# A change to a kernel

A Trainium2 kernel in Tile. Each change is traced through the code before it is run; then its result is given, and at the end why.

## The inputs

From the reference program:

~~~python
kernel_name = 'mk_adj_preln_d2_adj_128_641b36'
def setup_inputs(seed: int = 0):
    np.random.seed(seed)
    _w = jnp.asarray
    def _rec_inputs():
        import jax
        import jax.numpy as jnp
        _gk = jax.random.key(seed)
        x = -0.003407 + 1.001 * jax.random.normal(jax.random.fold_in(_gk, 1), (3327, 128), jnp.float32)
        _a = jax.random.bernoulli(jax.random.fold_in(_gk, 2), 0.00961827, (3327, 3327))
        _a = jnp.logical_or(_a, jnp.swapaxes(_a, -1, -2))
        _a = jnp.logical_or(_a, jnp.eye(3327, dtype=bool))
        _af = _a.astype(jnp.float32)
        _af = _af * jax.random.uniform(jax.random.fold_in(_gk, 3), (3327, 3327), jnp.float32, 0.05, 1)
        adj = _af
        return x, adj
    x, adj = _rec_inputs()
    def _L0_gnn_setup():
        import jax, jax.numpy as jnp
        import numpy as np
        N = 1024
        IN_DIM = 128
        OUT_DIM = 128
        HEADS = 4
        def _gatv2_head(x, A_shape, w1, w2, a, Wlin):
            x1 = x @ w1
            x2 = x @ w2
            E = jax.nn.leaky_relu(x1[:, None, :] + x2[None, :, :], negative_slope=0.01)
            s = E @ a
            s = jnp.tanh(s / 8.0) * 8.0
            s = jnp.exp(s) * A_shape
            s = s / jnp.sum(s, axis=-1, keepdims=True)
            out = s @ x @ Wlin.T
            return jax.nn.leaky_relu(out, negative_slope=0.01)
        key = jax.random.key(seed)
        ks = jax.random.split(key, 7)
        x = jax.random.normal(ks[0], (N, IN_DIM), dtype=jnp.float32)
        A_shape = jax.random.uniform(ks[1], (N, N), dtype=jnp.float32)
        w1 = jax.random.normal(ks[2], (HEADS, IN_DIM, OUT_DIM), dtype=jnp.float32)
        w2 = jax.random.normal(ks[3], (HEADS, IN_DIM, OUT_DIM), dtype=jnp.float32)
        a = jax.random.normal(ks[4], (HEADS, OUT_DIM), dtype=jnp.float32)
        Wlin = jax.random.normal(ks[5], (HEADS, OUT_DIM, IN_DIM), dtype=jnp.float32) * (1.0 / np.sqrt(IN_DIM))
        w = jax.random.normal(ks[6], (OUT_DIM * HEADS, OUT_DIM), dtype=jnp.float32)
        return {'x': x, 'A_shape': A_shape, 'w1': w1, 'w2': w2, 'a': a, 'Wlin': Wlin, 'w': w}
    _L0_gnn_all = _L0_gnn_setup()
    _L0_gnn_in = {k: v for k, v in _L0_gnn_all.items() if k in ('w1', 'w2', 'a', 'Wlin', 'w', )}
    del _L0_gnn_all
    def _L1_gnn_setup():
        import jax, jax.numpy as jnp
        import numpy as np
        N = 8192
        IN_DIM = 128
        OUT_DIM = 128
        EDGE_P = 0.002
        key = jax.random.key(seed)
        k1, k2, k3, k4 = jax.random.split(key, 4)
        H = jax.random.normal(k1, (N, IN_DIM), dtype=jnp.float32)
        A = (jax.random.uniform(k2, (N, N)) < EDGE_P).astype(jnp.float32)
        limit = np.sqrt(6.0 / (IN_DIM + OUT_DIM)).astype(np.float32)
        W = jax.random.uniform(k3, (OUT_DIM, IN_DIM), minval=-limit, maxval=limit, dtype=jnp.float32)
        bound = 1.0 / np.sqrt(IN_DIM)
        b = jax.random.uniform(k4, (OUT_DIM,), minval=-bound, maxval=bound, dtype=jnp.float32)
        return {'H': H, 'A': A, 'W': W, 'b': b}
    _L1_gnn_all = _L1_gnn_setup()
    _L1_gnn_in = {k: v for k, v in _L1_gnn_all.items() if k in ('W', 'b', )}
    del _L1_gnn_all
    return {
        "x": x,
        "adj": adj,
        "L0_gnn_w1": _L0_gnn_in["w1"],
        "L0_gnn_w2": _L0_gnn_in["w2"],
        "L0_gnn_a": _L0_gnn_in["a"],
        "L0_gnn_Wlin": _L0_gnn_in["Wlin"],
        "L0_gnn_w": _L0_gnn_in["w"],
        "L1_gnn_W": _L1_gnn_in["W"],
        "L1_gnn_b": _L1_gnn_in["b"],
    }
~~~

## The kernel

This version passes the check below. Parts that the changes do not touch are left out, as marked.

~~~python
from contextlib import ExitStack
import concourse.bass as bass
import concourse.tile as tile
from concourse import mybir
from concourse.bass import ds
from concourse.masks import make_identity
from concourse._compat import with_exitstack
F32 = mybir.dt.float32
AF = mybir.ActivationFunctionType
OP = mybir.AluOpType
AX = mybir.AxisListType
PSUM = bass.MemoryType.PSUM
P = 128
# ... lines 14 to 16 left out
BANK = 512
def _inv_sqrt(nc, pool, out, v):
# ... lines 19 to 26 left out
    nc.vector.tensor_scalar(q, q, -0.5, 1.5, op0=OP.mult, op1=OP.add)
    nc.vector.tensor_mul(out, r, q)
def _norm_relu(nc, pool, out, x):
    _, nb, d = x.shape
    big = [P, nb, d]
    tot = pool.tile([P, nb], F32, name="ln_tot")
    nc.vector.tensor_reduce(tot, x, AX.X, OP.add)
    mean = pool.tile([P, nb], F32, name="ln_mean")
    nc.vector.tensor_scalar(mean, tot, 1.0 / d, None, op0=OP.mult)
    nc.vector.tensor_sub(out, x, mean[:, :, None].to_broadcast(big))
    sq = pool.tile(big, F32, name="ln_sq")
    nc.scalar.activation(sq, out, AF.Square)
    sqs = pool.tile([P, nb], F32, name="ln_sqs")
    nc.vector.tensor_reduce(sqs, sq, AX.X, OP.add)
    var = pool.tile([P, nb], F32, name="ln_var")
    nc.vector.tensor_scalar(var, sqs, 1.0 / d, EPS, op0=OP.mult, op1=OP.add)
    rstd = pool.tile([P, nb], F32, name="ln_rstd")
    _inv_sqrt(nc, pool, rstd, var)
    nc.vector.scalar_tensor_tensor(out, out, 0.0, rstd[:, :, None].to_broadcast(big), op0=OP.max, op1=OP.mult)
# ... lines 46 to 48 left out
EXTRA = 40
HALF = 64
OVT = 3
FOUND = 2
FEAT = 64
BODY = 648
ROW = FEAT + BODY + FEAT
PROJ = 133
COLS = 645
WIDE = 712
WORK = 133
def _dense_layer0(tc, nc, x, adj, w1, w2, a, wlin, w, x_sb, ident):
    NP, D = x.shape
    H = w1.shape[0]
    NB = NP // P
    BIG = [P, NB, D]
    parts, at = [], 0
    while at < NP:
        width = 2 * BANK if NP - at > 3 * BANK else NP - at
        parts.append((at, width))
        at += width
# ... lines 70 to 73 left out
    with ExitStack() as l0:
        res = l0.enter_context(tc.tile_pool(name="d_res", bufs=1))
        h_sb = res.tile(BIG, F32, name="d_h")
        hT = res.tile([P, NP], F32, name="d_hT")
        x2T = res.tile([P, H, NP], F32, name="d_x2T")
        w1_sb = res.tile([P, H, D], F32, name="d_w1")
        wlinT = res.tile([P, H, D], F32, name="d_wlinT")
        w_sb = res.tile([P, H, D], F32, name="d_w")
        aT = res.tile([P, H], F32, name="d_aT")
        lin = res.tile([P, H, P], F32, name="d_lin")
        sel = res.tile([P, H, 63], F32, name="d_sel")
        nc.scalar.dma_start(w1_sb, w1.rearrange("h k d -> k h d"))
        nc.scalar.dma_start(w_sb, w.rearrange("(h k) d -> k h d", k=P))
        with tc.tile_pool(name="d_pre", bufs=1) as pre, tc.tile_pool(
            name="d_pre_ps", bufs=4, space=PSUM
        ) as pre_ps:
# ... lines 90 to 96 left out
            for h in range(H):
                nc.tensor.transpose(pt[:, h, :], wlin_sb[:, h, :], ident)
            nc.vector.tensor_copy(wlinT, pt)
            pt = pre_ps.tile([P, H, P], F32, name="d_pre_t")
            nc.tensor.transpose(pt[:, 1, :H], a_sb, ident[:H, :H])
            nc.vector.tensor_copy(aT, pt[:, 1, :H])
            nc.vector.tensor_scalar(lin, aT[:, :, None].to_broadcast([P, H, P]), SLOPE, None, op0=OP.mult)
            nc.vector.memset(sel, 0.0)
            nc.vector.tensor_scalar(sel[:, :, 31], aT, 1.0 - SLOPE, None, op0=OP.mult)
            _norm_relu(nc, pre, h_sb, x_sb)
            for b0 in range(0, NB, 4):
                n = min(4, NB - b0)
                pt = pre_ps.tile([P, 4, P], F32, name="d_pre_t")
                for k in range(n):
                    nc.tensor.transpose(pt[:, k, :], h_sb[:, b0 + k, :], ident)
                nc.vector.tensor_copy(hT[:, b0 * P:(b0 + n) * P], pt[:, :n, :].rearrange("p a b -> p (a b)"))
                for h in range(H):
                    px = pre_ps.tile([P, BANK], F32, name="d_pre_x")
                    nc.tensor.matmul(px[:, :n * P], w2_sb[:, h, :], hT[:, b0 * P:(b0 + n) * P], start=True, stop=True)
                    nc.scalar.copy(x2T[:, h, b0 * P:(b0 + n) * P], px[:, :n * P])
# ... lines 117 to 124 left out
        with tc.For_i(0, NB, 1) as ib:
            adjb = blk.tile([P, NP], F32, name="d_adjb")
# ... lines 127 to 138 left out
            nc.vector.tensor_scalar(bias, pp[:, :H], SLOPE / CAP, None, op0=OP.mult)
            outT = blk.tile([P, H, P], F32, name="d_outT")
            for h in range(H):
                s = spool.tile([P, NP], F32, name="d_s")
                for c0, width in parts:
                    chunks = [(o, min(BANK, width - o)) for o in range(0, width, BANK)]
                    ps = ps_sc.tile([P, 3, BANK], F32, name="d_ps")
                    for c, (o, n) in enumerate(chunks):
                        nc.tensor.matmul(ps[:, c, :n], lin[:, h, :], x2T[:, h, c0 + o:c0 + o + n], start=True, stop=False)
                    for m in range(32):
                        rs = []
                        for g in range(4):
                            r = rpool.tile([P, 3 * BANK - 256], F32, name="d_r")
                            rs.append(r)
                            u = x1T[:, h, 32 * g + m:32 * g + m + 1]
                            src = x2T[:, h, c0:c0 + width]
                            if g == 1:
                                nc.scalar.activation(r[:, :width], src, AF.Relu, bias=u, scale=1.0)
                            else:
                                nc.vector.tensor_scalar(r[:, :width], src, u, 0.0, op0=OP.add, op1=OP.max)
                        for c, (o, n) in enumerate(chunks):
                            for g in range(4):
                                nc.tensor.matmul(
                                    ps[32 * g:32 * g + 32, c, :n],
                                    sel[:, h, 31 - m:63 - m],
                                    rs[g][:, o:o + n],
# ... lines 165 to 167 left out
                    for c, (o, n) in enumerate(chunks):
                        nc.scalar.activation(s[:, c0 + o:c0 + o + n], ps[:, c, :n], AF.Tanh,
                                             bias=bias[:, h:h + 1], scale=1.0 / CAP)
                nc.scalar.activation(s, s, AF.Exp, scale=CAP)
                tot = tpool.tile([P, 1], F32, name="d_tot")
                nc.vector.scalar_tensor_tensor(s, s, 1.0, adjb, op0=OP.mult, op1=OP.mult, accum_out=tot)
# ... lines 174 to 176 left out
                for j0 in range(0, NB, 4):
                    n = min(4, NB - j0)
                    pt = ps_tr.tile([P, 4, P], F32, name="d_tr")
                    for k in range(n):
                        nc.tensor.transpose(pt[:, k, :], s[:, (j0 + k) * P:(j0 + k + 1) * P], ident)
# ... lines 182 to 190 left out
                nc.vector.tensor_scalar(o1, po[:, 0, :], inv, None, op0=OP.mult)
                o2 = tpool.tile([P, P], F32, name="d_o2")
                nc.vector.scalar_tensor_tensor(o2, o1, SLOPE, o1, op0=OP.mult, op1=OP.max)
                pq = ps_tr.tile([P, 4, P], F32, name="d_tr")
                nc.tensor.transpose(pq[:, 0, :], o2, ident)
# ... lines 196 to 200 left out
def _sparse_layers(tc, nc, x, adj, w1, w2, a, wlin, w, gw, gb, gb_sb, gwT, x_sb, dinv, flag, ident, out):
    NP, D = x.shape
    H = w1.shape[0]
    NB = NP // P
    BIG = [P, NB, D]
    SEG = NP // 64
    NT = 32
    NG = 9
    WT = 8
    NW = NT // WT
    LATE = 1
    with ExitStack() as l0:
        res = l0.enter_context(tc.tile_pool(name="res", bufs=1))
        dram = l0.enter_context(tc.tile_pool(name="dram", bufs=1, space=bass.MemoryType.DRAM))
        tables = [dram.tile([(NP + 1) * ROW], F32, name=f"table{k}") for k in range(2)]
        hT_d = dram.tile([P, NP], F32, name="hT_d")
        xn_d = dram.tile([NP, D], F32, name="xn_d")
        part1_d = dram.tile([D, NP], F32, name="part1_d")
        part2_d = dram.tile([D, NP], F32, name="part2_d")
        NS = -(-NB // 4)
        TURN = NP * P + HALF
        AT_d = dram.tile([NB * TURN], F32, name="AT_d")
# ... lines 223 to 232 stand in the diff
        hoff = res.tile([P, 2], F32, name="hoff")
        lower = res.tile([P, P], F32, name="lower")
        first = res.tile([P, 16], F32, name="first")
        rowid = res.tile([P, 1], F32, name="rowid")
        pa = l0.enter_context(tc.tile_pool(name="pa", bufs=1))
        pb = l0.enter_context(tc.tile_pool(name="pb", bufs=2))
        pat = l0.enter_context(tc.tile_pool(name="pat", bufs=3))
        ph = l0.enter_context(tc.tile_pool(name="ph", bufs=2))
        pr = l0.enter_context(tc.tile_pool(name="pr", bufs=2))
        pv = l0.enter_context(tc.tile_pool(name="pv", bufs=1))
        pe_ = l0.enter_context(tc.tile_pool(name="pe", bufs=1))
        ps_tr = l0.enter_context(tc.tile_pool(name="ps_tr", bufs=2, space=PSUM))
        ps_z = l0.enter_context(tc.tile_pool(name="ps_z", bufs=2, space=PSUM))
        ps_s = l0.enter_context(tc.tile_pool(name="ps_s", bufs=1, space=PSUM))
        ps_a = l0.enter_context(tc.tile_pool(name="ps_a", bufs=1, space=PSUM))
        ones = pv.tile([P, D], F32, name="xn")
# ... lines 249 to 262 stand in the diff
        nc.gpsimd.affine_select(tmask, tmask, [[8, 16]], OP.is_ge, 0.0, base=7, channel_multiplier=-1)
        nc.gpsimd.affine_select(qmask, ones[:, :8], [[-16, 8]], OP.is_ge, 0.0, base=0, channel_multiplier=1)
# ... lines 265 to 270 stand in the diff
            return ps_tr.tile([P, 4, P], F32, name="tr").rearrange("p a b -> p (a b)")
        def inv_root(y, v):
            n = v.shape[1]
            yi, vi = y.bitcast(mybir.dt.int32), v.bitcast(mybir.dt.int32)
            nc.vector.tensor_scalar(yi, vi, 1, None, op0=OP.arith_shift_right)
            nc.vector.tensor_scalar(yi, yi, -1.0, float(0x5F3759DF), op0=OP.mult, op1=OP.add)
            yield
            q = pb.tile([P, n], F32, name="q")
            for _ in range(3):
                nc.vector.tensor_mul(q, y, y)
                nc.vector.scalar_tensor_tensor(q, q, -0.5, v, op0=OP.mult, op1=OP.mult)
                nc.vector.scalar_tensor_tensor(y, q, 1.5, y, op0=OP.add, op1=OP.mult)
                yield
        def finished(b):
            return max(0, 4 * (b // 4) - 2)
        def load(b):
            blks[b].adjb = pa.tile([P, NP], F32, name="adjb")
            nc.sync.dma_start(blks[b].adjb, adj[b * P:(b + 1) * P, :])
        def prep(b, k):
            adjb = blks[b].adjb
            csum = pb.tile([P, 6], F32, name="csum")
            sums = [4]
            deg = pb.tile([P, 1], F32, name="deg")
            yield
            def tables_step(j0):
                n = min(4, NB - j0)
                pt = ps_tr.tile([P, 4, P], F32, name="tr")
                for q in range(n):
                    nc.tensor.transpose(pt[:, q, :], adjb[:, (j0 + q) * P:(j0 + q + 1) * P], ident)
                at = pat.tile([P, 4, P], F32, name="at") if b else blks[0].at[j0 // 4 % 4]
                nc.scalar.copy(at[:, :n, :], pt[:, :n, :])
                at0 = b * TURN + j0 * P * P
                eng = nc.scalar if b else nc.sync
                eng.dma_start(AT_d[at0:at0 + n * P * P].rearrange("(b p c) -> p b c", p=P, c=P), at[:, :n, :])
                js = range(min(n, finished(b) - j0))
                if len(js):
                    known.append(known_step(j0, js, at))
            def known_step(j0, js, at):
                assert all(blks[j0 + q].closed for q in js)
                pq = bank()
                for q in js:
                    nc.tensor.matmul(pq[:, :P], x_sb[:, j0 + q, :], at[:, q, :], start=(q == 0), stop=(q == js[-1]))
                yield
                if j0 == 0:
                    k.part1 = pb.tile([P, P], F32, name="part1", bufs=1)
                    nc.scalar.copy(k.part1, pq[:, :P])
# ... lines 317 to 321 left out
            def known_on():
                known[:] = [f for f in known if next(f, "end") != "end"]
            SOME = 8 + 4 * 32
            cand = pb.tile([P, 2, SOME + 4 * 32], F32, name="cand", bufs=1)
# ... lines 326 to 332 left out
            part = NP // 4
            for sgm in range(64):
                if sgm % 32 == 0:
                    codes = pa.tile([P, 2, part], mybir.dt.uint16, name="codes")
                    for i in range(2):
                        c0 = (sgm // 16 + i) * part
                        nc.vector.scalar_tensor_tensor(codes[:, i], adjb[:, c0:c0 + part], 0.0, code[:, c0:c0 + part],
                                                       op0=OP.not_equal, op1=OP.mult, accum_out=csum[:, sgm // 16 + i:sgm // 16 + i + 1])
                        lo, hi = max(c0, b * P), min(c0 + part, (b + 1) * P)
                        if lo < hi:
                            diag = pb.tile([P, P], F32, name="lq", bufs=1)[:, :hi - lo]
                            mine = codes[:, i, lo - c0:hi - c0]
                            nc.vector.scalar_tensor_tensor(diag, mine, -1.0, ident[:, lo - b * P:hi - b * P], op0=OP.mult, op1=OP.mult,
                                                           accum_out=csum[:, sums[0]:sums[0] + 1])
                            nc.vector.tensor_tensor(mine, mine, diag, OP.add)
# ... lines 348 to 358 left out
                    tables_step(tab_at)
                    tab_at += 4
            while tab_at < NB or known:
                known_on()
                if tab_at < NB:
                    tables_step(tab_at)
                    tab_at += 4
                yield
            k.turned = True
            if b:
                k.hTb = pb.tile([P, P], F32, name="hTb")
                nc.sync.dma_start(k.hTb, hT_d[:, b * P:(b + 1) * P])
            hTb = k.hTb
# ... lines 372 to 378 stand in the diff
                top = lists[:, 8 * r:8 * r + 8]
                nc.vector.max(top, flat)
                yield
                if 8 * r + 8 < 2 * SLOTS + EXTRA:
                    nc.vector.match_replace(out=flat, in_to_replace=top, in_values=flat, imm_value=0.0)
                yield
            for r in range(SLOTS // 4):
                yield from select(r)
            lq = pb.tile([P, 4, 8, 16], F32, name="lq", bufs=1)
            nc.vector.tensor_tensor(lq, modsel.rearrange("p (q s) -> p q s", q=8)[:, None].to_broadcast([P, 4, 8, 16]),
                                    lists[:, :64].rearrange("p (c s) -> p c s", c=4)[:, :, None, :].to_broadcast([P, 4, 8, 16]), OP.mult)
            yield
            yield
            yield
            pm = bank()
            for c in range(4):
                nc.tensor.matmul(pm[:, 16 * c:16 * c + 16], lq[:, c].rearrange("p q s -> p (q s)"), tmask, start=True, stop=True)
            yield
            idx = pb.tile([P, NW, 16], mybir.dt.int32, name="idx")
# ... lines 398 to 407 stand in the diff
            dv = pb.tile([P, 3], F32, name="dv", bufs=4)
            nc.vector.tensor_scalar(dv[:, 1:2], deg, 1.0, 1e-30, op0=OP.add, op1=OP.max)
            nc.vector.tensor_scalar(dv[:, 2:], deg, 1.0, 0.0, op0=OP.add, op1=OP.is_gt)
            k.dv = dv
            yield
            ext = lists[:, 64:]
            some = pb.tile([P, EXTRA], F32, name="some")
            cnt = pb.tile([P, 1], F32, name="cnt")
# ... lines 416 to 421 stand in the diff
            nc.tensor.matmul(pm[:, :1], lower, cnt, start=True, stop=True)
            yield
            nc.vector.tensor_sub(ext[:, 40:41], hoff[:, :1], pm[:, :1])
            end = pb.tile([P, 1], F32, name="end")
            nc.vector.tensor_sub(end, ext[:, 40:41], cnt)
            yield
            lsum = pb.tile([P, 1], F32, name="lsum")
            nc.vector.tensor_reduce(lsum, lists[:, :64 + EXTRA], AX.X, OP.add)
            miss = pb.tile([P, 1], F32, name="miss")
            nc.vector.tensor_reduce(miss, csum[:, :sums[0]], AX.X, OP.add)
            nc.vector.tensor_tensor(miss, lsum, miss, OP.not_equal)
            nc.vector.tensor_add(flag, flag, miss)
# ... lines 434 to 471 stand in the diff
            yield
            pm = bank()
            nc.tensor.matmul(pm, hTb, w1_sb.rearrange("p h d -> p (h d)"), start=True, stop=True)
            x1b = pb.tile([P, H * D], F32, name="x1b")
            nc.scalar.copy(x1b, pm)
            yield
            pm = bank()
            for h in range(H):
                nc.tensor.matmul(pm[:, h * P:(h + 1) * P], w1_sb[:, h, :], hTb, start=True, stop=True)
            x1n = pb.tile([P, H, P], F32, name="x1n")
            nc.scalar.activation(x1n, pm[:, :H * P].rearrange("p (h i) -> p h i", h=H), AF.Copy, scale=-1.0)
            pmx = pb.tile([P, 16, H], F32, name="pmx")
            nc.vector.tensor_tensor(pmx, tmask[:, :, None].to_broadcast([P, 16, H]),
                                    p_all[:, b, None, :H].to_broadcast([P, 16, H]), OP.mult)
            yield
            yield
            pm = bank()
            nc.tensor.matmul(pm[:, :16 * H], modsel, pmx.rearrange("p t h -> p (t h)"), start=True, stop=True)
            pex = pb.tile([P, 16, H], F32, name="pex")
            nc.scalar.copy(pex, pm[:, :16 * H].rearrange("p (t h) -> p t h", h=H))
            k.x1b, k.x1n, k.pex = x1b, x1n, pex
            yield
        def rows_in():
            state["turn"] += 1
            return pgs[state["turn"] % 4].tile([P, WT, WIDE], F32, name="g")
        def gather(b, hb, w):
            k = blks[b]
            tab = tables[b % 2].rearrange("(r u) -> r u", u=1)
            if w == NW:
                if b + hb == 0:
                    state["over"] = pe_.tile([P, OVT, WIDE], F32, name="ge")
                    nc.vector.memset(state["over"][HALF:, FOUND:], 0.0)
                g, n, at = state["over"], FOUND, k.idxo[:, hb]
                rows = b * P + HALF * hb
                c0, n0 = (0, FEAT + COLS) if hb == 0 else (FEAT, BODY + FEAT)
# ... lines 507 to 520 stand in the diff
            assert blks[b].turned
            tab, of = tables[b % 2], AT_d[b * TURN:(b + 1) * TURN]
            nc.sync.dma_start(tab[FEAT + BODY:FEAT + BODY + NP * ROW].rearrange("(p r c) -> p r c", p=P, c=ROW)[:, :, :2 * FEAT],
# ... lines 524 to 530 stand in the diff
            for hp in range(2):
                z = ps_z.tile([P, 2, BANK], F32, name="z")
# ... lines 533 to 542 stand in the diff
                        slot()
# ... lines 544 to 549 stand in the diff
                                            k.x1n[:, 2 * hp:2 * hp + 2, r0:r0 + 32, None].to_broadcast([P, 2, 32, 16]), OP.max)
# ... lines 551 to 562 stand in the diff
            f0 = k.f0[hb]
            nt, nk, nm = (WT, 4, 2) if w < NW else (OVT, OVT, 1)
            ssb = ph.tile([P, BANK], F32, name="ssb", bufs=1)
            nc.scalar.copy(ssb[:, :nk * P], s[:, :nk * P])
# ... lines 567 to 573 stand in the diff
            for q in range(nk):
                nc.tensor.transpose(pt[:, q, :], ssb[:, q * P:(q + 1) * P], ident)
            yield
            sc = pb.tile([P, WT, H], F32, name="sc")
            nc.vector.tensor_tensor(sc[:, :nt].rearrange("p (m k) h -> p m k h", m=nm),
                                    pt.rearrange("p k (h m) -> p m k h", m=32)[:, :nm, :nk],
                                    g[:, :, f0 + D:f0 + D + H].rearrange("p (m k) h -> p m k h", m=nm), OP.add)
            nc.vector.tensor_add(sc[:, :nt], sc[:, :nt], k.pex[:, 8 * hb:8 * hb + 8] if w < NW else
                                 k.ex[:, OVT * hb:OVT * hb + OVT, 42:42 + H])
            yield
            yield
            th = pb.tile([P, WT, H], F32, name="th")
            nc.scalar.activation(th[:, :nt], sc[:, :nt], AF.Tanh, scale=1.0 / CAP)
            pe = pb.tile([P, WT, H], F32, name="pe")
            nc.scalar.activation(pe[:, :nt], th[:, :nt], AF.Exp, scale=CAP)
            yield
            yield
            if w == 0:
                k.ag = ps_a.tile([P, 2, 256], F32, name="ag")
            ag = k.ag
            if w < NW:
                wt = pv.tile([P, WT, H, 8], F32, name="wt", bufs=2)
                nc.vector.tensor_tensor(wt, pe[:, :, :, None].to_broadcast([P, WT, H, 8]),
                                        wq[:, :, None, :].to_broadcast([P, WT, H, 8]), OP.mult)
# ... lines 598 to 602 left out
                for t in range(WT):
                    u, cg = t // 4, t % 4
                    nc.tensor.matmul(ag[32 * cg:32 * cg + 32, u, :WORK], wt[:, t].rearrange("p h q -> p (h q)"),
                                     g[:, t, f0:f0 + WORK], start=(w == 0 and t < 4), stop=False, skip_group_check=True)
                allow("g")
                return
            am = pb.tile([P, OVT, HALF], F32, name="am", bufs=1)
            wo = pv.tile([P, OVT, 8, H, 8], F32, name="wo")
            for t in range(OVT):
                nc.vector.scalar_tensor_tensor(am[:, t, :], code[:, :HALF], k.ex[:, OVT * hb + t, 41:42], g[:, t, BODY * hb:BODY * hb + HALF],
                                               op0=OP.is_equal, op1=OP.mult)
                nc.vector.tensor_tensor(wo[:, t], pe[:, t, None, :, None].to_broadcast([P, 8, H, 8]),
                                        am[:, t].rearrange("p (g q) -> p g q", q=8)[:, :, None, :].to_broadcast([P, 8, H, 8]), OP.mult)
                yield
            yield
            yield
            yield
# ... lines 620 to 627 stand in the diff
            ag, b = k.ag, k.b
            yield
            rec = pv.tile([P, 2], F32, name="rec")
            nc.vector.reciprocal(rec, ag[:, :, WORK - 1])
            yield
            yield
            agn = pv.tile([P, 2, D], F32, name="agn")
            for u in range(2):
                nc.scalar.activation(agn[:, u, :], ag[:, u, :D], AF.Copy, scale=rec[:, u:u + 1])
            yield
            yield
            yield
            pt = ps_tr.tile([P, 4, P], F32, name="tr")
            for u in range(2):
                nc.tensor.transpose(pt[:, u, :], agn[:, u, :], ident)
            if hb == 0:
                k.agT = pv.tile([P, 16, H, 8], F32, name="agT")
            nc.scalar.copy(k.agT[:, 8 * hb:8 * hb + 8].rearrange("p t h q -> p (t h q)"), pt[:, :2].rearrange("p a b -> p (a b)"))
# ... lines 646 to 654 left out
            nc.scalar.copy(outT, po)
            yield
            nc.vector.scalar_tensor_tensor(outT, outT, SLOPE, outT, op0=OP.mult, op1=OP.max)
# ... lines 658 to 665 left out
            st = pb.tile([P, 1], F32, name="st")
            nc.vector.scalar_tensor_tensor(xn, x_sb[:, b, :], 1.0, py[:, 0, :], op0=OP.mult, op1=OP.add, accum_out=st)
            nc.vector.tensor_scalar(st, st, -1.0 / D, None, op0=OP.mult)
# ... lines 669 to 672 left out
            nc.scalar.activation(cen, xn, AF.Relu, bias=st, scale=1.0)
            nc.scalar.activation(sq, xn, AF.Square, bias=st, scale=1.0, accum_out=k.dv[:, :1])
# ... lines 675 to 677 left out
            nc.tensor.transpose(pt[:, 0, :], cen, ident)
            nc.scalar.copy(sq, pt[:, 0, :])
            nc.vector.tensor_scalar(k.dv[:, :1], k.dv[:, :1], 1.0 / D, EPS, op0=OP.mult, op1=OP.add)
            yield
            rs = pb.tile([P, 2], F32, name="rs")
            yield from inv_root(rs, k.dv[:, :2])
            nc.vector.tensor_mul(dinv[:, b:b + 1], rs[:, 1:], k.dv[:, 2:])
# ... lines 685 to 688 left out
            nc.vector.scalar_tensor_tensor(cen, ph1[:, 0, :], rs[:, :1], gb_sb, op0=OP.mult, op1=OP.add)
            yield
            nc.scalar.activation(x_sb[:, b, :], cen, AF.Copy, scale=dinv[:, b:b + 1])
            k.closed = True
            yield
        blks = []
        for b in range(NB):
            k = Blk()
            k.f0 = FEAT, 0
            k.g, k.b, k.ready, k.turned, k.closed = {}, b, False, False, False
            blks.append(k)
        NCODE = 20
        NLIST = 42
        NPREP = 72
        SLOTP = 6 * 2 * NG
        AHEAD = 0.5
        preps = [prep(b, blks[b]) for b in range(NB)]
# ... lines 706 to 712 stand in the diff
                while done[b] < NPREP and b * NPREP + done[b] < upto:
                    if next(preps[b], "end") == "end":
                        done[b] = NPREP
                    else:
                        done[b] += 1
                        assert done[b] < NPREP
        def fetch():
            while state["fetched"] < len(fetches):
                b, hb, w = fetches[state["fetched"]]
                kind = "ge" if b < NB and w == NW else "g"
                if state[kind] == 0 or (b < NB and not blks[b].ready):
                    return
                state[kind] -= 1
                if b == NB:
# ... lines 727 to 731 left out
                state["fetched"] += 1
        def allow(kind):
            state[kind] += 1
# ... lines 735 to 739 left out
        def arrived(k, hb, w):
            while any(q[0] is k and q[1:3] == (hb, w) for q in queue):
                issue()
        def slot():
            state["slot"] += 1
            t = state["slot"] / SLOTP
            for todo in (tails, ends):
                todo[:] = [f for f in todo if next(f, "end") != "end"]
# ... lines 748 to 750 left out
            if state["early"] is not None and next(state["early"], "end") == "end":
                state["early"] = None
        PIECE = 11
        PAIR = 2
        BEGUN = 12
        strips = {}
        early = {s: range(finished(4 * s), finished(4 * s) + BEGUN) for s in (1, 2, 3) if finished(4 * s) + BEGUN < NB - 3}
        def columns(v, part):
            at = 0
            while at < len(part):
                s, j = part[at]
                n = 1
                while n < 4 and at + n < len(part) and part[at + n] == (s, j + n):
                    n += 1
                for b in range(4 * s, min(4 * s + 4, NB)):
                    a0 = b * TURN + j * P * P
                    c0 = (b - 4 * s) * P
                    yield v[:, at:at + n, c0:c0 + P], AT_d[a0:a0 + n * P * P].rearrange("(j p i) -> p j i", p=P, i=P)
                at += n
        def strip(part):
# ... lines 771 to 775 left out
            for at, key in enumerate(part):
                strips[key] = v[:, at]
        def begin():
            work = [(s, j) for s in early for j in early[s]]
# ... lines 780 to 782 left out
            thirds = pa.tile([P, NP], F32, name="adjb")[:, :3 * PAIR * BANK].rearrange("p (k j i) -> p k j i", k=3, j=PAIR)
# ... lines 784 to 792 left out
            for i, (s, j) in enumerate(work):
                assert blks[j].closed
                if j == early[s][0]:
                    po = bank()
                nc.tensor.matmul(po, x_sb[:, j, :], thirds[:, i // PAIR % 3, i % PAIR], start=(j == early[s][0]), stop=(j == early[s][-1]))
                if i % PAIR == PAIR - 1:
                    bring(i // PAIR + 3)
                if j == early[s][-1]:
                    part2 = pv.tile([P, H, P], F32, name="outT").rearrange("p h i -> p (h i)")
                    nc.scalar.copy(part2, po)
                    nc.sync.dma_start(part2_d[:, 4 * s * P:4 * s * P + BANK], part2)
                for _ in range(4):
                    yield
        def first_column(s):
            return early[s][-1] + 1 if s in early else finished(4 * s)
        def strip_in(s):
            n = min(4, NB - 4 * s)
            r0 = pr.tile([P, 2, BANK], F32, name="r0").rearrange("p k (b d) -> p k b d", b=4)[:, :, :n]
            r1 = pr.tile([P, 2, BANK], F32, name="r1").rearrange("p k (b d) -> p k b d", b=4)[:, :, :n]
            rows = slice(4 * s * P, (4 * s + n) * P)
# ... lines 813 to 815 left out
            if s in early:
                nc.sync.dma_start(r0[:, 1], part2_d[:, rows].rearrange("p (b i) -> p b i", b=n))
            return n, rows, r0, r1
        def strip_out(s, po, n, rows, r0, r1):
            ot, t, xo = r0[:, 1], r1[:, 1], r0[:, 0]
            po = po[:, :n * P].rearrange("p (b i) -> p b i", b=n)
            if s in early:
                nc.vector.tensor_add(ot, po, ot)
            if finished(4 * s):
                nc.vector.tensor_add(ot, ot if s in early else po, r1[:, 0])
            elif s not in early:
                nc.scalar.copy(ot, po)
# ... lines 828 to 830 left out
            for k in range(n):
                nc.tensor.transpose(pt[:, k, :], ot[:, k, :], ident)
            nc.vector.tensor_add(t, pt[:, :n, :], x_sb[:, 4 * s:4 * s + n, :])
            nc.vector.tensor_tensor(t, t, dinv[:, 4 * s:4 * s + n, None].to_broadcast([P, n, D]), OP.mult)
            nc.vector.scalar_tensor_tensor(xo, t, 0.0, xo, op0=OP.max, op1=OP.add)
# ... lines 836 to 841 left out
        def layer1():
            ending, sums, ins = [], {}, {}
            for i, (s, j) in enumerate(work):
# ... lines 845 to 847 left out
                if s not in sums:
                    sums[s] = ps_z.tile([P, 2, BANK], F32, name="z")[:, 0]
# ... lines 850 to 855 left out
                ending[:] = [f for f in ending if next(f, "end") != "end"]
# ... lines 857 to 863 left out
        fetches = [(b, hb, w) for b in range(NB) for hb in range(2) for w in range(NW + 1)] + [(NB, 0, i) for i in range(len(pieces))]
        with tc.tile_pool(name="pre", bufs=1) as pre, ExitStack() as images:
            lent = pe_.tile([P, OVT, WIDE], F32, name="ge").rearrange("p t c -> p (t c)")[:, :16 * P]
            blks[0].at = list(lent.rearrange("p (i k c) -> p i k c", i=4, k=4)[:, i] for i in range(4))
            lent = [pr.tile([P, 2, BANK], F32, name=name) for name in ("r0", "r1", "r0", "r1")]
# ... lines 869 to 881 left out
            nc.scalar.dma_start(a_bc, a[None, :, :].to_broadcast([P, H, D]))
            nc.scalar.dma_start(w1_sb, w1.rearrange("h k d -> k h d"))
            rq3 = pre.tile([P, 8, 16], F32, name="rq3")
            nc.gpsimd.affine_select(rq3, ones[:, :1].to_broadcast([P, 8, 16]), [[-1, 8], [-8, 16]], OP.is_equal, 0.0,
                                    base=0, channel_multiplier=1)
            rq = pre.tile([P, 8], F32, name="rq")
            nc.vector.tensor_reduce(rq, rq3, AX.X, OP.add)
            nc.vector.tensor_copy(modsel.rearrange("p (q s) -> p q s", q=8), rq[:, :, None].to_broadcast([P, 8, 16]))
            mean = pre.tile([P, NB, 2], F32, name="mean")
            wa = pre.tile([P, 3 * H], F32, name="wa")
            zero = pre.tile([32, ROW // 4], F32, name="zero")
            nc.vector.memset(zero, 0.0)
            nc.sync.dma_start(AT_d.rearrange("(b s) -> b s", b=NB)[:, NP * P:], zero[:NB, :HALF])
            nc.sync.dma_start(tables[0][NP * ROW:].rearrange("(k u) -> k u", k=4), zero[:4])
            nc.sync.dma_start(tables[1][NP * ROW:].rearrange("(k u) -> k u", k=4), zero[:4])
            def norm(b0, n):
# ... lines 898 to 902 left out
                nc.vector.tensor_scalar(var, mean[:, b0:b0 + n, 1], EPS, None, op0=OP.add)
                neg = pre.tile([P, n], F32, name=f"neg{b0}")
                nc.vector.tensor_scalar(neg, mean[:, b0:b0 + n, 0], -1.0, None, op0=OP.mult)
# ... lines 906 to 909 left out
                for k in range(n):
                    if b0:
                        nc.gpsimd.tensor_scalar(cen[:, k], x_sb[:, b0 + k], neg[:, k:k + 1], 0.0, op0=OP.add, op1=OP.max)
                    else:
                        nc.scalar.activation(cen[:, k], x_sb[:, b0 + k], AF.Relu, bias=neg[:, k:k + 1], scale=1.0)
                return cen, rstd
            def weights_of_scores():
                nc.vector.tensor_mul(prod, w2_sb, a_bc)
                nc.vector.tensor_reduce(wa[:, :H], prod, AX.X, OP.add)
# ... lines 919 to 932 left out
            def turn(i):
# ... lines 934 to 954 left out
                px = ps_a.tile([P, 2, 256], F32, name="ag")[:, 0, :12 * H].rearrange("p (k c) -> p k c", k=4)
# ... lines 956 to 1025 left out
        pgs = [l0.enter_context(tc.tile_pool(name=f"pg{i}", bufs=1)) for i in range(4)]
        with tc.manual_schedule():
# ... lines 1028 to 1030 left out
            rs = {}
# ... lines 1032 to 1055 left out
def _dense_layer1(tc, nc, adj, gb_sb, gwT, x_sb, dinv, ident, out):
    NP = adj.shape[0]
    NB = NP // P
    D = gwT.shape[1]
    BIG = [P, NB, D]
    with ExitStack() as l1:
        res = l1.enter_context(tc.tile_pool(name="res1", bufs=1))
# ... lines 1063 to 1118 left out
):
    nc = tc.nc
    NP, D = x.shape
    NB = NP // P
    BIG = [P, NB, D]
    const = ctx.enter_context(tc.tile_pool(name="const", bufs=1))
    ident = const.tile([P, P], F32, name="ident")
# ... lines 1126 to 1132 left out
    with tc.tile_pool(name="chk", bufs=1) as chk, tc.tile_pool(name="chk_ps", bufs=1, space=PSUM) as chk_ps:
        one = chk.tile([P, 1], F32, name="one")
        nc.vector.memset(one, 1.0)
        pf = chk_ps.tile([1, 1], F32, name="chk_f")
        nc.tensor.matmul(pf, flag, one, start=True, stop=True)
# ... lines 1138 to 1171 left out
~~~

## The check

Each version is built for the chip and then run in the instruction-level simulator with its race detector on. The run must end, and the outputs must be finite and agree with the reference within bounds. A version can fail by a data race, a semaphore race, a deadlock, NaN or inf, wrong values, a read of memory that it has not written, or a refusal by the build. The simulator fills memory that was never written with NaN and refuses most reads of bytes that still belong to an earlier tile. Tile gives a tile its slot at its first write; tiles of one tag take their slots in the order in which the code first writes them, while other ready work may be reordered; a deadlock over slots is found when the kernel is built.

## Change 1, to the kernel above

~~~diff
--- before.py
+++ after.py
@@ -223,10 +223,11 @@
         w1_sb = res.tile([P, H, D], F32, name="w1_sb")
         wlinT = res.tile([P, H, D], F32, name="wlinT")
         w_sb = res.tile([P, H, D], F32, name="w_sb")
-        sel = res.tile([P, H, 63], F32, name="sel")
+        sel = res.tile([P, H, 33], F32, name="sel")
         p_all = res.tile([P, NB, 2 * H], F32, name="p_all")
         code = res.tile([P, NP], mybir.dt.uint16, name="code")
-        epos = res.tile([P, 2 * OVT], F32, name="epos")
+        epos = res.tile([P, 2 * FOUND], F32, name="epos")
+        rolled = res.tile([P, P], F32, name="rolled")
         tmask = res.tile([P, 16], F32, name="tmask")
         modsel = res.tile([P, P], F32, name="modsel")
         qmask = res.tile([P, 8], F32, name="qmask")
@@ -249,14 +250,14 @@
         nc.vector.memset(ones, 1.0)
         nc.vector.memset(flag, 0.0)
         nc.gpsimd.iota(code, [[-1, NP]], base=NP, channel_multiplier=0, allow_small_or_imprecise_dtypes=True)
-        nc.gpsimd.iota(epos, [[-P, 2 * OVT]], base=2 * NP, channel_multiplier=-1, allow_small_or_imprecise_dtypes=True)
+        nc.gpsimd.iota(epos, [[-P, 2 * FOUND]], base=2 * NP, channel_multiplier=-1, allow_small_or_imprecise_dtypes=True)
         nc.gpsimd.iota(first[:, :8], [[8, 8]], base=0, channel_multiplier=0, allow_small_or_imprecise_dtypes=True)
         nc.gpsimd.iota(first[:, 8:], [[0, 8]], base=FEAT, channel_multiplier=0, allow_small_or_imprecise_dtypes=True)
         nc.vector.tensor_scalar(first, first, float(NP * ROW), None, op0=OP.add)
         nc.gpsimd.iota(rowid, [[0, 1]], base=0, channel_multiplier=1, allow_small_or_imprecise_dtypes=True)
-        nc.vector.tensor_scalar(hoff[:, :1], rowid, float(HALF), float(OVT * P), op0=OP.is_ge, op1=OP.mult)
+        nc.vector.tensor_scalar(hoff[:, :1], rowid, float(HALF), float(FOUND * P), op0=OP.is_ge, op1=OP.mult)
         nc.vector.tensor_scalar(hoff[:, 1:], hoff[:, :1], float(FOUND * P), None, op0=OP.add)
-        nc.vector.tensor_scalar(rowid, hoff[:, :1], -HALF / (OVT * P), rowid, op0=OP.mult, op1=OP.add)
+        nc.vector.tensor_scalar(rowid, hoff[:, :1], -HALF / (FOUND * P), rowid, op0=OP.mult, op1=OP.add)
         for down in (hoff, rowid):
             nc.vector.tensor_scalar(down, down, -1.0, float(NP), op0=OP.mult, op1=OP.add)
         nc.gpsimd.affine_select(tmask, ones[:, :16], [[-8, 16]], OP.is_ge, 0.0, base=0, channel_multiplier=1)
@@ -265,6 +266,8 @@
         nc.gpsimd.affine_select(qmask, qmask, [[16, 8]], OP.is_ge, 0.0, base=15, channel_multiplier=-1)
         nc.gpsimd.affine_select(lower, ones, [[1, P]], OP.is_gt, 0.0, base=0, channel_multiplier=-1)
         nc.gpsimd.affine_select(lower[:, HALF:], lower[:, HALF:], [[0, HALF]], OP.is_ge, 0.0, base=-HALF, channel_multiplier=1)
+        for c in range(2):
+            nc.vector.tensor_copy(rolled[:, c * HALF:(c + 1) * HALF], ident[:, (1 - c) * HALF:(2 - c) * HALF])
         class Blk:
             pass
         def bank():
@@ -372,7 +375,7 @@
             nc.scalar.activation(adjb, adjb, AF.Copy, accum_out=deg)
             if 0 < b < NB - 1:
                 load(b + 1)
-            lists = pb.tile([P, 64 + 46], F32, name="lists")
+            lists = pb.tile([P, 64 + 51], F32, name="lists")
             k.lists = lists
             flat = cand[:, :, :SOME]
             def select(r):
@@ -398,10 +401,6 @@
             nc.vector.scalar_tensor_tensor(idx, pm[:, :64].rearrange("p (c t) -> p c t", c=4), -float(ROW),
                                            first[:, None, :].to_broadcast([P, NW, 16]), op0=OP.mult, op1=OP.add)
             k.idx = idx
-            k.qv = pb.tile([P, 16 * NW, 8], mybir.dt.bfloat16, name="qv")
-            big = [P, 16 * NW, 8]
-            nc.vector.scalar_tensor_tensor(k.qv, pm[:, :64, None].to_broadcast(big), 0.0, qmask[:, None, :].to_broadcast(big),
-                                           op0=OP.is_gt, op1=OP.mult)
             yield
             for r in range(SLOTS // 4, SLOTS // 4 + EXTRA // 8):
                 yield from select(r)
@@ -416,6 +415,8 @@
             nc.vector.tensor_scalar(some, ext[:, :EXTRA], 0.0, None, op0=OP.is_gt, op1=OP.add, accum_out=cnt)
             nc.scalar.copy(ext[:, 41:42], rowid)
             nc.scalar.copy(ext[:, 42:42 + H], p_all[:, b, H:])
+            nc.scalar.copy(ext[:, 46:47], rowid)
+            nc.scalar.copy(ext[:, 47:47 + H], p_all[:, b, :H])
             yield
             yield
             pm = bank()
@@ -434,38 +435,40 @@
             nc.vector.tensor_tensor(miss, end, hoff[:, 1:], OP.is_lt)
             nc.vector.tensor_add(flag, flag, miss)
             yield
-            oi = pb.tile([P, 2 * OVT * P], F32, name="oi")
-            places = [t.rearrange("p (c e) -> p c e", c=2)[:, :, :FOUND * P] for t in (oi, code[:, :2 * OVT * P])]
-            own = oi.rearrange("p (c u e) -> p c u e", c=2, e=HALF)[:, :, 2 * FOUND:]
-            for u in range(2):
-                nc.scalar.activation(own[:, :, u], ident.rearrange("p (c e) -> p c e", c=2), AF.Copy, scale=1.0 - u)
-            nc.vector.tensor_scalar(places[0], places[1], ext[:, 40:41], None, op0=OP.is_le)
-            yield
-            nc.vector.scalar_tensor_tensor(places[0], places[1], end, places[0], op0=OP.is_gt, op1=OP.mult)
+            oi = pb.tile([P, 2 * FOUND * P], F32, name="oi")
+            nc.vector.tensor_scalar(oi, code[:, :2 * FOUND * P], ext[:, 40:41], None, op0=OP.is_le)
+            yield
+            nc.vector.scalar_tensor_tensor(oi, code[:, :2 * FOUND * P], end, oi, op0=OP.is_gt, op1=OP.mult)
             k.oi = oi
             yield
             yield
             yield
             pm = bank()
             ex_ps = pm[:, :2 * OVT * 46].rearrange("p (t c) -> p t c", c=46)
-            for t in range(2 * OVT):
-                nc.tensor.matmul(ex_ps[:, t, :], oi[:, t * P:(t + 1) * P], ext, start=True, stop=True)
+            for c in range(2):
+                for t in range(FOUND):
+                    nc.tensor.matmul(ex_ps[:, OVT * c + t, :], oi[:, (FOUND * c + t) * P:(FOUND * c + t + 1) * P], ext[:, :46],
+                                     start=True, stop=True)
+                nc.tensor.matmul(ex_ps[:, OVT * c + FOUND, :], rolled if c else ident, ext[:, 5:51], start=True, stop=True)
             yield
             ex = pb.tile([P, 2 * OVT, 46], F32, name="ex")
             nc.scalar.copy(ex, ex_ps)
             yield
-            rel = pb.tile([P, 2 * OVT], F32, name="rel")
-            nc.vector.tensor_sub(rel, epos, ex[:, :, 40])
-            big = [P, 2 * OVT, EXTRA]
+            found = ex.rearrange("p (c t) u -> p c t u", c=2)[:, :, :FOUND]
+            rel = pb.tile([P, 2, FOUND], F32, name="rel")
+            nc.vector.tensor_sub(rel, epos.rearrange("p (c t) -> p c t", c=2), found[:, :, :, 40])
+            big = [P, 2 * FOUND, EXTRA]
             hit = pb.tile(big, F32, name="lq", bufs=1)
-            nc.vector.tensor_tensor(hit, rel[:, :, None].to_broadcast(big), code[:, None, :EXTRA].to_broadcast(big), OP.is_equal)
-            yield
-            nc.vector.tensor_mul(hit, hit, ex[:, :, :EXTRA])
-            hits = pb.tile([P, 2 * OVT], F32, name="hits")
+            nc.vector.tensor_tensor(hit, rel.rearrange("p c t -> p (c t)")[:, :, None].to_broadcast(big),
+                                    code[:, None, :EXTRA].to_broadcast(big), OP.is_equal)
+            yield
+            hit_v = hit.rearrange("p (c t) u -> p c t u", c=2)
+            nc.vector.tensor_mul(hit_v, hit_v, found[:, :, :, :EXTRA])
+            hits = pb.tile([P, 2 * FOUND], F32, name="hits")
             nc.vector.tensor_reduce(hits, hit, AX.X, OP.add)
-            idxo = pb.tile([P, 2, OVT], mybir.dt.int32, name="idxo")
+            idxo = pb.tile([P, 2, FOUND], mybir.dt.int32, name="idxo")
             for c in range(2):
-                nc.vector.tensor_scalar(idxo[:, c], hits[:, c * OVT:(c + 1) * OVT], -float(ROW), float(NP * ROW + FEAT * c),
+                nc.vector.tensor_scalar(idxo[:, c], hits[:, c * FOUND:(c + 1) * FOUND], -float(ROW), float(NP * ROW + FEAT * c),
                                         op0=OP.mult, op1=OP.add)
             k.idxo, k.ex = idxo, ex
             k.ready = True
@@ -507,14 +510,12 @@
                 nc.sync.dma_start(g[:HALF, FOUND, :n0], tables[b % 2][:NP * ROW].rearrange("(r c) -> r c", c=ROW)[rows:rows + HALF, c0:c0 + n0])
             else:
                 g, n, at = rows_in(), WT, k.idx[:, w, WT * hb:WT * hb + WT]
-            whole = (b, hb, w) in ((0, 0, 0), (0, 0, 1), (0, 0, 2), (0, 0, 3), (0, 0, NW), (0, 1, 0), (0, 1, 1), (0, 1, 2), (0, 1, 3), (0, 1, NW))
-            bound = {} if whole else dict(bounds_check=NP * ROW - 1, oob_is_err=False)
             def one(t):
                 lo, hi = (0, FEAT + COLS) if hb == 0 else (0, BODY + FEAT)
                 if w < NW:
                     lo, hi = (8 * t, hi) if hb == 0 else (0, BODY + 8 * t + 8)
                 return nc.gpsimd.indirect_dma_start(out=g[:, t, lo:hi], out_offset=None, in_=tab,
-                                                    in_offset=bass.IndirectOffsetOnAxis(ap=at[:, t:t + 1], axis=0), **bound)
+                                                    in_offset=bass.IndirectOffsetOnAxis(ap=at[:, t:t + 1], axis=0))
             queue.extend((k, hb, w, partial(one, t)) for t in range(n))
             k.g[hb, w] = g
         def weights(b):
@@ -524,7 +525,7 @@
                               of[FEAT:].rearrange("(p r c) -> p r c", p=P, c=P))
             nc.sync.dma_start(tab[:FEAT].rearrange("(p c) -> p c", p=16), of[:FEAT].rearrange("(p c) -> p c", p=16))
         def stage_z(k, hb, m, slot):
-            n = 4 * P if m < 8 else OVT * P
+            n = 4 * P if m < 8 else FOUND * P
             arrived(k, hb, m // 2)
             g = k.g[hb, m // 2]
             out = []
@@ -533,10 +534,13 @@
                 r = pr.tile([P, 2, BANK], F32, name=f"r{hp}")
                 for i in range(2):
                     h = 2 * hp + i
+                    c0 = k.f0[hb] + PROJ + h * D
                     for q in range(n // P):
-                        nc.tensor.matmul(z[:, i, q * P:(q + 1) * P], g[:, m % 2 * 4 + q, k.f0[hb] + PROJ + h * D:k.f0[hb] + PROJ + (h + 1) * D], ident,
+                        nc.tensor.matmul(z[:, i, q * P:(q + 1) * P], g[:, m % 2 * 4 + q, c0:c0 + D], ident,
                                          is_transpose=True, start=(q == 0 or m < 8), stop=(m < 8), skip_group_check=True)
                     if m == 8:
+                        nc.tensor.matmul(z[:, i, n:n + HALF], g[:HALF, FOUND, c0:c0 + D], ident[:HALF, :HALF],
+                                         is_transpose=True, start=False, stop=False, skip_group_check=True)
                         nc.tensor.matmul(z[:, i, :n], k.x1b[:, h * D:(h + 1) * D], k.oi[:, hb * n:(hb + 1) * n],
                                          start=False, stop=True, skip_group_check=True)
                     if i == 0:
@@ -544,6 +548,8 @@
                 slot()
                 if m == 8:
                     nc.scalar.activation(r[:, :, :n], z[:, :, :n], AF.Relu)
+                    nc.vector.tensor_tensor(r[:, :, n:n + HALF], z[:, :, n:n + HALF],
+                                            k.x1n[:, 2 * hp:2 * hp + 2, HALF * hb:HALF * hb + HALF], OP.max)
                 else:
                     r0 = HALF * hb + 32 * (m % 2)
                     nc.vector.tensor_tensor(r.rearrange("p h (i s) -> p h i s", s=16), z.rearrange("p h (i s) -> p h i s", s=16),
@@ -551,12 +557,14 @@
                 out.append(r)
             return out
         def stage_r(k, hb, m, rs):
-            n = 4 * P if m < 8 else OVT * P
+            n = 4 * P if m < 8 else FOUND * P + HALF
             at = m % 2
-            if at == 0:
-                k.s = ps_s.tile([P, BANK], F32, name="s")
+            if state["scores"] is None:
+                state["scores"] = ps_s.tile([P, BANK], F32, name="s")
+                nc.vector.memset(state["scores"], 0.0)
+            k.s = state["scores"]
             for h in range(H):
-                nc.tensor.matmul(k.s[32 * h:32 * h + 32, :n], sel[:, h, 31 - at:63 - at], rs[h // 2][:, h % 2, :n],
+                nc.tensor.matmul(k.s[32 * h:32 * h + 2, :n], sel[:, h, 31 - at:33 - at], rs[h // 2][:, h % 2, :n],
                                  start=(at == 0), stop=(at == 1 or m == 8))
         def finish(k, hb, w):
             g, s = k.g.pop((hb, w)), k.s
@@ -567,7 +575,7 @@
             if w < NW:
                 wq = pb.tile([P, WT, 8], F32, name="wq")
                 diag = bass.AP(g.tensor, g.offset + BODY * hb, [list(g.ap[0]), [WIDE + 8, 8], [1, 8]])
-                nc.vector.tensor_tensor(wq, diag, k.qv[:, 16 * w + WT * hb:16 * w + WT * hb + WT], OP.mult)
+                nc.vector.tensor_tensor(wq, diag, qmask[:, None, :].to_broadcast([P, WT, 8]), OP.mult)
             yield
             yield
             pt = ps_tr.tile([P, 4, P], F32, name="tr")
@@ -620,8 +628,9 @@
             yield
             for t in range(OVT):
                 for u in range(2):
-                    nc.tensor.matmul(ag[:, u, :WORK], wo[:, t, 4 * u:4 * u + 4].rearrange("p g h q -> p (g h q)"),
-                                     g[:, t, f0:f0 + WORK], start=False, stop=(t == OVT - 1), skip_group_check=True)
+                    own = slice(0, P if t < FOUND else HALF)
+                    nc.tensor.matmul(ag[:, u, :WORK], wo[own, t, 4 * u:4 * u + 4].rearrange("p g h q -> p (g h q)"),
+                                     g[own, t, f0:f0 + WORK], start=False, stop=(t == OVT - 1), skip_group_check=True)
             allow("ge")
             tails.append(close(k, hb))
         def close(k, hb):
@@ -706,7 +715,7 @@
         queue = deque()
         done = [0] * NB
         state = {"slot": 0, "fetched": 0, "g": 4, "ge": 1}
-        state["early"], state["turn"] = None, -1
+        state["early"], state["turn"], state["scores"] = None, -1, None
         ends, tails = [], []
         def advance(upto):
             for b in range(NB):
~~~

### Trace

1. Hunks in order.
- a. `sel` 63→33 columns, `epos` 6→4, new `rolled` [P,P] in `res`.
- b. `epos` iota, `hoff`, `rowid` use FOUND*P=256 in place of OVT*P=384.
- c. two VectorE copies fill `rolled` from `ident`.
- d. `lists` 110→115 columns.
- e. `k.qv` removed.
- f. two ScalarE copies into `ext[:,46:51]`.
- g. `oi` 768→512 columns; `ex_ps` matmuls split into found and own tiles; `rel`, `hit`, `hits`, `idxo` cover FOUND only.
- h. bounds check removed from the gathers.
- i. `stage_z` at m=8: n=256, new 64-wide transpose into `z`, new VectorE max into `r`.
- j. `stage_r`: one persistent PSUM tile `s`, memset once; matmuls write 2 partitions; n=320 at m=8.
- k. `wq` takes `qmask` in place of `qv`.
- l. last `ag` matmuls contract 64 partitions at t=2.
- m. `state["scores"]`.

2. `sel` (a, j). The reads are `31-at:33-at`: 31:33 and 30:32, inside 33. Its fill lies in left-out lines 956 to 1025. At at=0 column 31 goes to partition 32h, at at=1 to 32h+1, as in the old 32-wide slice.

3. Offsets (b). NP=3328 follows from `NB = NP // P`, NB=26. `hoff0` = NP−256·(p≥64), `hoff1` = hoff0−256, `rowid` = NP−(p mod 64), since −64/256·256 = −64. `code[j]` = NP−j. `oi[p,j]`=1 for j from 256·half+prefix up to +cnt. Half 0 holds columns 0..255, half 1 columns 256..511, and `k.oi[:, hb*n:(hb+1)*n]` with n=256 takes the same ranges. `epos` = 2NP−128t−p with t=2c+t', so `rel` = NP−(j−start), which matches `code[:EXTRA]`. Capacity stays 256 a half through `end < hoff[:,1:]`.

4. `rolled` and `ext` (c, d, f, g). Columns 0:64 copy `ident[:,64:128]`, so rolled[p,j]=1 at p=j+64; columns 64:128 give p=j−64. Same partitions in and out, SBUF, fp32. `ext` is 51 wide: 0:40 from `select` (104/8 = 13 rounds with SLOTS=32), 40 by `tensor_sub`, 41, 42:46, 46 and 47:51 by copies, all ahead of the matmuls. `ext[:,5:51]` is 46 wide; output column 41 is `rowid`, 42:46 is `p_all[:,b,:H]`. At c=1 output partition j<64 carries row j+64 with rowid NP−j, which `am` matches against `code[:, :HALF]`. `ex_ps` takes 276 fp32 of a 512 bank, disjoint columns, each start and stop.

5. Is `p_all[:, :H]` the right term for own rows? The old path added x1 through `oi`, computed Relu(z+x1), and took `p_all[:,b,H:]`. The new path computes max(z, −x1) with `x1n` (`scale=-1.0`), which is Relu(z+x1)−x1. The regular path uses that max form and pairs it with `pex`, built from `p_all[:, b, None, :H]`. Same form, same columns.

6. `z` at m=8 (i). `z[:,i]` is one bank. q=0 has start=True; it clears the bank's bits and writes 0:128. q=1 writes 128:256 with bits clear. The new transpose takes `g[:HALF,2,c0:c0+128]`, 64 by 128, with a 64×64 identity, giving 128 partitions by columns 256:320, bits clear, so it overwrites. The `x1b` matmul then adds on 0:256, where the Trainium skill, PSUM page, says an fp32 transpose does set the bits. `g[:HALF, FOUND]` is written by the sync DMA in `gather`. `r[:, :, 256:320]` is written by VectorE with one PSUM input, all operands from partition 0; `stage_r` reads 0:320, all written.

7. Row tiles. The new transpose has K=64 from partition 0, between K=128 neighbours in the same bank; so do the `ag` matmuls at t=2. The hazard that page names is two different row tiles in one bank. All of these start at row 0, and TensorE matmuls complete in program order. No second row tile appears.

8. ScalarE Relu reads `z[:,:,0:256]` while VectorE reads `z[:,:,256:320]`, same two banks. Is this a collision? Both are views of one pool tile, and Tile serializes same-bank pairs of two engines within a tensor.

9. Persistent `s` (j). First trip: memset writes all 128×512 with 0. m=0 (start) clears bits in quadrant h and overwrites partitions 32h, 32h+1 with (score, 0); m=1 adds (0, score). At m=8, at=0, columns 0:320 are overwritten; 320:384 keep scores of m=6,7, finite. `finish` copies `s[:, :384]`: other partitions hold the memset zeros. After transposing, q=2 rows 64..127 are stale tokens; m index <nm selects columns 32h+m. The next m with at=0 must follow the ScalarE copy. With bufs=1 and a fresh tile per pair, the passing code likely traced the copy before the next tile's first write; on one tile that trace order becomes a write-after-read edge. The driver, lines 1028 to 1055, is left out.

10. Own tile, partitions 64..127 (l). `sc` adds the stale score, `g` zeros from `memset(state["over"][HALF:, FOUND:])`, and `ex` of other rows; Tanh bounds it. `am` multiplies by zero `g`. The matmul now drops these rows; operands both start at partition 0 with 64 rows.

11. Bounds check removed (h). An empty slot has code 0, so idx = `first` = NP·ROW+8t for hb=0, reading lo=8t to 709: table offsets NP·ROW+8t up to NP·ROW+709. For hb=1, NP·ROW+64 plus 648+8t+8 ≤ 712 ends at NP·ROW+776 at t=7. The table holds (NP+1)·776, so the last byte fits exactly. `idxo` empty: NP·ROW+64c, lengths 709 and 712, same limits. Both pad rows are written from `zero[:4]`, 4×194 = 776. Do later writes spoil the pad? `weights` writes from 712 over NP·ROW elements, first 128 of each 776: the last run starts at NP·ROW−64 and ends at NP·ROW+64, so the pad's first 64 elements are written from `of[FEAT:]`, whose last 64 are the TURN tail, zeroed by the `AT_d[:, NP*P:]` DMA. Table 1's pad is now read for the first time, at b=1; its zero DMA is in `pre`, on a tracked DRAM tile.

12. `qv` removed (e, k). It masked slots skipped by the bounds check. Now empty slots fetch the pad. `diag` for hb=0 reads columns 8t..8t+8 of g[:,t], pad elements 8t.., zero by step 11. For hb=1 it reads 648+8t.., pad elements 712+8t.., untouched zeros. So `wq`=0, and `wt`=0 with finite `pe`. `qmask[:,None,:]` broadcast is [P,8,8], matching. The removed instruction carried a PSUM read of `pm`, which `idx` still makes. `wq` now has two SBUF inputs, both from partition 0.

13. Space: `rolled` adds 512 B; `sel` drops 480 B, `oi` 2×1 KiB, `qv` 2×1 KiB. PSUM use is unchanged at one bank for `s`.

14. Weighing. No fault follows from the printed lines. The riskiest new access is the unchecked gather into the pad row, closed by `tables[k][NP*ROW:]` zeroing and the exact 776 limit; next are the persistent `s`, closed by its memset and step 9's edge, and the left-out fill of `sel` in 33 columns. The forecast is a pass.

Verdict before the run: it passes the check (chance of passing: 72 in 100).

### Result

The version passed the check. It also gave the right result on a Trainium2 chip.

## Why change 1 passed

A near version failed with a data race:

~~~text
PsumBankConflict: PSUM bank conflict (core 0): PE WRITE(ag_1170) and the earlier PE WRITE(ag_1170) both use PSUM bank 7, partitions 0-31, and nothing orders them: the earlier instruction is PE instruction #466 and engine PE is only synchronized with PE instructions through #440. PSUM collision: two Tensor Engine matmuls from different row tiles (stationary operands at SBUF partitions 0 and 32, tiling mode 32x128) write the same PSUM bank quadrant (partitions 0-127 and 0-127) without ordering. The PE array runs different row tiles of one tiling mode concurrently; on trn2 this is NRT error 1004 (PSUM_COLLISION) at 4 or more fp32 columns per matmul and silently wrong sums at 1-2 columns.
[cut]
~~~

From that version to this one:

~~~diff
--- before.py
+++ after.py
@@ -629,5 +629,5 @@
             for t in range(OVT):
                 for u in range(2):
-                    own = slice(0, P) if t < FOUND else slice(32 * u, 32 * u + 32)
+                    own = slice(0, P if t < FOUND else HALF)
                     nc.tensor.matmul(ag[:, u, :WORK], wo[own, t, 4 * u:4 * u + 4].rearrange("p g h q -> p (g h q)"),
                                      g[own, t, f0:f0 + WORK], start=False, stop=(t == OVT - 1), skip_group_check=True)
~~~

The weak place is the last pair of `ag` matmuls. `ag` is `[P, 2, 256]` fp32, 2 KiB, one bank. `ag[:, 0, :WORK]` and `ag[:, 1, :WORK]` are columns 0:133 and 256:389 of that bank, on all 128 partitions.

The near version contracted `slice(32 * u, 32 * u + 32)` at t=2: partitions 0:32 for u=0 and 32:64 for u=1. These two back-to-back matmuls are the pair in the message, which names `ag_1170`, bank 7 and stationary operands at partitions 0 and 32: only this line differs from the version that passed.

The rule stands in the message and in the Trainium skill, PSUM page, which agree. Different row tiles of one tiling mode run concurrently, so two of them must not write one bank and quadrant unsynchronized, even at disjoint columns. At 133 columns the message predicts error 1004; no chip run of the near version is shown.

Here `own = slice(0, P if t < FOUND else HALF)` gives both matmuls partitions 0:64, the same row tile. The extra 32 rows add zeros: `am` keeps only column j in partition j through `is_equal`, so that row is nonzero for one u only. The earlier writes `ag[32 * cg:32 * cg + 32, u, :WORK]` take `wt` from partition 0, the same row tile.

The trace in hindsight. Step 7 decided it: "All of these start at row 0", tested against the row-tile hazard. Step 14 left the `ag` matmuls out of its ranking, though the near version broke there.

Steps resting on left-out lines or a guess:
- Step 2: the fill of `sel`.
- Step 3: NP=3328 does not follow from `NB = NP // P`; `x` has 3327 rows and the padding is not printed.
- Step 4: SLOTS=32 is not printed.
- Step 9: the driver's order.

The pass settles, for these inputs, the `sel` fill, the reuse of `s`, the shared `z` reads of step 8 and the pad-row gathers. The chip run also gave the right result.

To carry over. When a change narrows a matmul's contraction to a partition slice, list the start partition of each neighbouring matmul and the PSUM bank it writes. Different row tiles of one tiling mode that write one bank and quadrant without ordering collide even at disjoint columns, so size the tile in bytes to see whether its halves share a bank.
